# A change to a kernel

A Trainium2 kernel in Tile. Each change is traced through the code before it is run; then its result is given, and at the end why.

## The inputs

The reference program's inputs, by name, type and shape:

~~~text
L0_attn_src: float32 [4, 1024, 128]
L0_attn_ln1_g: float32 [128]
L0_attn_ln1_b: float32 [128]
L0_attn_ln2_g: float32 [128]
L0_attn_ln2_b: float32 [128]
L0_attn_W1: float32 [128, 512]
L0_attn_b1: float32 [512]
L0_attn_W2: float32 [512, 128]
L0_attn_b2: float32 [128]
L0_ffn_gate_w: float32 [8, 128]
L0_ffn_w1: float32 [8, 512, 128]
L0_ffn_b1: float32 [8, 512]
L0_ffn_w2: float32 [8, 128, 512]
L0_ffn_b2: float32 [8, 128]
L0_ffn_sw1: float32 [512, 128]
L0_ffn_sb1: float32 [512]
L0_ffn_sw2: float32 [128, 512]
L0_ffn_sb2: float32 [128]
L0_c: float32 [4, 128]
L0_wmod: float32 [128, 768]
~~~

## The kernel

This version passes the check below. Parts that the changes do not touch are left out, as marked.

~~~python
from contextlib import ExitStack
import concourse.bass as bass
import concourse.tile as tile
from concourse import mybir
from concourse._compat import with_exitstack
from concourse.masks import make_identity
F32 = mybir.dt.float32
BF16 = mybir.dt.bfloat16
I32 = mybir.dt.int32
AF = mybir.ActivationFunctionType
ALU = mybir.AluOpType
AX = mybir.AxisListType
P = 128
D = 128
B, S = 4, 1024
H, DH = 16, 8
W = 32
QT_N = 64
F = 512
NF = F // P
E = 8
BT = 4
GR = 256
SOON = 5
NSOON = (2 * 512 * SOON - E * (GR - 1)) // GR
REST = 2 * 4096 - NSOON * GR
NBIG = (REST // P - E) // 2
NSMALL = REST // P + E - 1 - 2 * NBIG
NLATE = NBIG + NSMALL
NG = NSOON + NLATE
LIST = 4096 + GR
ROWS = E * LIST + E * GR
WROW = F + NF * D + NF
TPB = S // P
NT = B * TPB
NBLK = NT // BT
LATE = NBLK - 3
EPS = 1e-5
MASKED = -1e9
# ... lines 40 to 58 left out
):
    nc = tc.nc
    cp = ctx.enter_context(tc.tile_pool(name="const", bufs=1))
    def const(name, shape, dtype=F32):
        return cp.tile(shape, dtype, tag=name, name=name)
    one = ctx.enter_context(tc.tile_pool(name="one", bufs=1))
    two = ctx.enter_context(tc.tile_pool(name="two", bufs=2))
    small = ctx.enter_context(tc.tile_pool(name="small", bufs=3))
# ... lines 67 to 69 left out
    def load_x(b, half):
        t0 = b * TPB + half * BT
        nc.sync.dma_start(xr[:, t0 : t0 + BT, :], x_v[b][:, half * BT : (half + 1) * BT, :])
    load_x(0, 0)
    ct = two.tile([P, B], F32, tag="yg", name="ct", bufs=3)
    nc.sync.dma_start(ct, c_t)
    wm = two.tile([P, 6 * D], F32, tag="ex", name="wm", bufs=3)
# ... lines 77 to 83 left out
    psb = ctx.enter_context(tc.tile_pool(name="psb", bufs=3, space=bass.MemoryType.PSUM))
    pss = ctx.enter_context(tc.tile_pool(name="pss", bufs=1, space=bass.MemoryType.PSUM))
    shared_bank = ctx.enter_context(tc.tile_pool(name="psq", bufs=1, space=bass.MemoryType.PSUM)).tile(
        [P, 512], F32, tag="shared", name="shared_bank"
    )
    engines = mybir.EngineType
# ... lines 90 to 94 left out
    def bank(name, shape=None):
        return pss.tile(shape or [P, 512], F32, tag="bank", name=name)
    def bcast(v, n=BT):
        return v.unsqueeze(1).to_broadcast([P, n, D])
    ones_p = const("ones_p", [P, P], BF16)
    tri_p = const("tri_p", [P, P], BF16)
    nc.vector.memset(ones_p, 1.0)
    def warm(n):
        for k in range(n):
            nc.tensor.matmul(
                shared_bank, lhsT=ones_p, rhs=ones_p.unsqueeze(1).to_broadcast([P, BT, P]),
                start=True, stop=True,
            )
    warm(14)
    ident_gate = const("ident_gate", [P, D + E])
    ident, gate = ident_gate[:, 0:D], ident_gate[:, D : D + E]
# ... lines 111 to 113 left out
    scb = one.tile([P, BT * P], F32, tag="x1t", name="scb").rearrange("p (b q) -> p b q", q=P)
# ... lines 115 to 123 left out
    SUB, PARTS, SPAN = 16, 3, 3 * W
    RQ = SUB + PARTS
    near = const("near", [P, 3, SPAN], BF16)
    far = const("far", [P, 8, P], BF16)
    def mask_rows(rows, first):
        for sign in (1, -1):
            nc.gpsimd.affine_select(
                out=rows, in_=rows, pattern=[[sign * first, rows.shape[1]], [-sign, rows.shape[2]]],
                compare_op=ALU.is_ge, fill=MASKED, base=W, channel_multiplier=sign,
            )
    def make_near():
        nc.gpsimd.memset(near[0:32, :, :], 0.0)
        mask_rows(near[0:32, :, :], 32)
    def make_far():
        nc.gpsimd.memset(far[0:32, :, :], 1.0)
        nc.gpsimd.memset(far[0:SUB, :, :], 0.0)
        mask_rows(far[0:SUB, :, :], SUB)
    def to_groups(rows):
        for g in range(1, 4):
            nc.sync.dma_start(rows[32 * g : 32 * (g + 1), :, :], rows[0:32, :, :])
    DV = DH + 1
    v9s = [const(f"v9{i}", [P, TPB, H // 2, 3, DV]) for i in range(2)]
    def of_heads(v9, t):
        return v9[:, t, :, 0:3:2, 0:DH]
    tri = const("tri", [P, E, E])
    npads = [const(f"npad{i}", [P, 4, P], BF16) for i in range(2)]
    hot = two.tile([P, SUB], F32, tag="yg", name="hot", bufs=3)
    nc.vector.tensor_reduce(hot, ident.rearrange("p (b r) -> p r b", r=SUB), AX.X, ALU.max)
    h2t = const("h2t", [P, NT * P])
    SETS = 8
    lists = tc.dram_tile([ROWS, D + 2], F32, name="lists")
    results = tc.dram_tile([2 * NT * P + (E + 2) * SETS * P, D], F32, name="results")
    list_of = const("list_of", [P, E])
    place_of = const("place_of", [P, NT])
    blanks = [
        two.tile([P, SETS, D + 2], F32, tag="wg", name=f"blank{k}", bufs=4) for k in range(3)
    ]
    def whole(rows):
        return rows.bitcast(I32)
    def make_blank(k):
        nc.gpsimd.memset(blanks[k], 0.0)
    def make_lists():
        nc.gpsimd.tensor_scalar(half_b2, half_b2, 0.5, None, ALU.mult)
        make_blank(0)
        nc.gpsimd.affine_select(
            out=tri_p, in_=ones_p, pattern=[[1, P]], compare_op=ALU.is_gt,
            fill=0.0, base=0, channel_multiplier=-1,
        )
        nc.gpsimd.iota(
            list_of, pattern=[[LIST, E]], base=0, channel_multiplier=0,
            allow_small_or_imprecise_dtypes=True,
        )
        nc.gpsimd.iota(
            place_of, pattern=[[2 * BT * P, NBLK], [1, BT]], base=0, channel_multiplier=2 * BT,
            allow_small_or_imprecise_dtypes=True,
        )
    def clear_lists(e):
        blank = blanks[e % 3]
        nc.gpsimd.iota(
            whole(blank)[:, :, D + 1], pattern=[[1, SETS]], base=2 * NT * P + e * SETS * P,
            channel_multiplier=SETS,
        )
        r0 = min(e, E) * LIST + max(e - E, 0) * SETS * P
        end = r0 + (LIST if e < E else SETS * P)
        while r0 < end:
            n = min(SETS, (end - r0) // P)
            nc.sync.dma_start(
                lists[r0 : r0 + n * P, :].rearrange("(p n) c -> p n c", n=n), blank[:, 0:n, :]
            )
            r0 += n * P
    make_near()
    to_groups(near)
    make_far()
    g1 = const("g1", [P, D])
    nc.sync.dma_start(g1, ln1_g.partition_broadcast(P))
    b1f = const("b1f", [P, D])
    nc.sync.dma_start(b1f, ln1_b.partition_broadcast(P))
    fb2 = two.tile([P, D], F32, tag="xt", name="fb2")
    nc.sync.dma_start(fb2, ffb2.partition_broadcast(P))
    gb2 = two.tile([P, 2, D], F32, tag="yg", name="gb2", bufs=3)
    nc.sync.dma_start(gb2[:, 0, :], ln2_g.partition_broadcast(P))
    nc.sync.dma_start(gb2[:, 1, :], ln2_b.partition_broadcast(P))
    f1 = const("f1", [P, F])
    nc.sync.dma_start(f1, ffw1)
    f2 = const("f2", [P, NF, D])
    nc.sync.dma_start(f2, ffw2.rearrange("(c p) d -> p c d", p=P))
    fb1 = const("fb1", [P, NF])
    nc.sync.dma_start(fb1, ffb1)
    nc.sync.dma_start(gate, gate_t)
    for b in range(1, B):
        load_x(b, 0)
        load_x(b, 1)
    half_b2 = const("half_b2", [P, D])
    nc.sync.dma_start(half_b2, b2[E].partition_broadcast(P))
    ws = const("ws", [P, WROW])
    nc.sync.dma_start(ws, wcat[E * P : (E + 1) * P, :])
    to_groups(far)
    stats = {}
    BY_SCALAR = "b"
    def measure(src, tag):
        st = small.tile([P, BT, 6], F32, tag="st", name=f"st_{tag}")
        mv = small.tile([P, BT, 2], F32, tag="mv", name=f"mv_{tag}")
        rs = small.tile([P, BT], F32, tag="rs", name=f"rs_{tag}")
# ... lines 227 to 233 left out
        if tag[0] in BY_SCALAR:
            nm = small.tile([P, BT], F32, tag="nmean", name=f"nm_{tag}")
# ... lines 236 to 238 left out
    def apply(dst, src, tag):
        mv, rs, nm = stats.pop(tag)
        for t in range(BT):
            if nm is not None:
                nc.scalar.activation(
                    dst[:, t, :], src[:, t, :], AF.Identity,
                    bias=nm[:, t : t + 1], scale=rs[:, t : t + 1],
                )
                continue
            nc.vector.tensor_scalar(
                dst[:, t, :], src[:, t, :], mv[:, t, 0:1], rs[:, t : t + 1], ALU.subtract, ALU.mult
            )
    def wide_bank(name):
        return psb.tile([P, 2, 512], F32, tag="big", name=name)[:, 0, :]
    def turned(dst, src, scale, shift, name, space=bank):
        pt = space(name)
        for t in range(BT):
            nc.tensor.transpose(pt[:, t * P : (t + 1) * P], src[:, t, :], ident)
        nc.scalar.activation(dst, pt, AF.Identity, bias=shift, scale=scale)
    modt = const("modt", [P, 4, B])
    mod = const("mod", [P, B, 3, D])
    early = one.tile([P, NF * BT * P], F32, tag="hf", name="early")
    early = early.rearrange("p (s b a d) -> p s b a d", s=2, b=B, d=D)
    raw, signs = early[:, 0, :, :, :], early[:, 1, :, :, :]
    def modulation_columns():
        pm = bank("pmt")
        for k, a in enumerate((0, 1, 3, 4)):
            nc.tensor.matmul(
                pm[:, k * B : (k + 1) * B], lhsT=wm[:, a * D : (a + 1) * D], rhs=sc,
                start=True, stop=True,
            )
        pm = pm[:, 0 : 4 * B].rearrange("p (k b) -> p k b", b=B)
        nc.vector.tensor_copy(modt, pm)
        for k in (1, 3):
            nc.vector.tensor_scalar(modt[:, k, :], modt[:, k, :], 1.0, None, ALU.add)
    def modulation_rows():
        pm = psb.tile([P, B, 2, D], F32, tag="big", name="pmr")
        for b in range(B):
            for k, a in enumerate((2, 5)):
                nc.tensor.matmul(
                    pm[:, b, k, :], lhsT=scb[:, b, :], rhs=wm[:, a * D : (a + 1) * D],
                    start=True, stop=True, skip_group_check=True,
                )
        return pm
    def modulation_raw(pm):
        nc.scalar.activation(raw, pm, AF.Copy, scale=4.0)
    def modulation_signs():
        nc.vector.tensor_scalar(signs, raw, 0.0, 0.5, ALU.is_ge, ALU.subtract)
    def modulation_sizes():
        nc.vector.tensor_tensor(raw, raw, signs, ALU.mult)
    def modulation_gates():
        for k, dst in ((1, mod[:, :, 2, :]), (0, raw[:, :, 0, :])):
            nc.vector.scalar_tensor_tensor(
                dst, raw[:, :, k, :], 0.5, signs[:, :, k, :], ALU.max, ALU.mult
            )
    def modulation_maps():
        for k in range(2):
            g = gb2[:, k, :].unsqueeze(1).to_broadcast([P, B, D])
            nc.vector.tensor_tensor(mod[:, :, k, :], raw[:, :, 0, :], g, ALU.mult)
    heads = {}
    normed = {}
    def half_of(b, half):
        t0 = b * TPB + half * BT
        return xr[:, t0 : t0 + BT, :]
    def measure_x(b, half):
        measure(half_of(b, half), f"a{b}_{half}")
    def apply_x(b, half):
        if (b, half) == (0, 1):
            n4 = two.tile([P, BT, D], F32, tag="y", name="n4_0_1")
        else:
            n4 = one.tile([P, BT, D], F32, tag="n4", name=f"n4_{b}_{half}")
        apply(n4, half_of(b, half), f"a{b}_{half}")
        normed[b, half] = n4
    def keys(b, half):
        if half == 0:
            heads[b] = (
                two.tile([P, S], F32, tag="kt", name=f"kt{b}"),
                two.tile([P, 4, S], F32, tag="ks", name=f"ks{b}"),
                two.tile([P, 2 * TPB - 2, H // 2, 3, DV], F32, tag="win", name=f"win{b}"),
            )
        kt, ks, _ = heads[b]
# ... lines 320 to 324 left out
    def spread_keys(b, half, j):
        kt, ks, _ = heads[b]
        cols = slice(half * BT * P, (half + 1) * BT * P)
        if j < 2:
            nc.vector.tensor_scalar(ks[:, j, cols], kt[:, cols], blk[:, j : j + 1], None, ALU.mult)
        else:
            nc.scalar.activation(ks[:, j, cols], kt[:, cols], AF.Copy, scale=blk[:, j : j + 1])
# ... lines 332 to 351 left out
    def window(t, qi):
        return min(max(t * P + qi * QT_N - W, 0), S - P)
    def offset(t, qi):
        return (t * P + qi * QT_N - window(t, qi)) // W
    nms, nqs, exps, pos = {}, {}, {}, {}
    def scores(i):
        b, t = divmod(i, TPB)
        kt, ks, _ = heads[b]
        ps = [psb.tile([P, 2, 512], F32, tag="big", name=f"s_{i}_{gp}") for gp in range(2)]
# ... lines 361 to 368 left out
        for to, rows, q0, k0 in tiles:
# ... lines 370 to 376 left out
        for to, rows, q0, k0 in tiles:
# ... lines 378 to 383 left out
    def peaks(i):
        nm = small.tile([P, H], F32, tag="nm", name=f"nm{i}")
        ps = scored.pop(i)
        for gp in range(2):
            nc.vector.tensor_reduce(
                nm[:, 8 * gp : 8 * gp + 8].rearrange("p (g j) -> p g j", g=2),
                ps[gp][:, :, 0 : 4 * SPAN].rearrange("p g (j k) -> p g j k", k=SPAN),
                AX.X, ALU.max, negate=True,
            )
        maxes[i] = nm
    small_done, scored, maxes, spare = {}, {}, {}, {}
    def parts_of(i):
        nm = maxes.pop(i)
        parts = npads[i % 2].rearrange("p j (g r) -> p r g j", r=32)[:, SUB:RQ, :, :]
        rest = small.tile([P, H], F32, tag="rest", name=f"rest{i}")
        by_group = lambda v: v.rearrange("p (g j) -> p g j", j=4)
        nc.gpsimd.tensor_copy(parts[:, 0, :, :], by_group(nm))
        nc.gpsimd.tensor_tensor(by_group(rest), by_group(nm), parts[:, 0, :, :], ALU.subtract)
        nc.gpsimd.tensor_copy(parts[:, 1, :, :], by_group(rest))
        nc.gpsimd.tensor_tensor(
            parts[:, 2, :, :], by_group(rest), parts[:, 1, :, :], ALU.subtract
        )
    def maxima(i):
        if i + 1 < NT:
            pq = spare.pop(i + 1)
        else:
            pq = psb.tile([P, 2, 512], F32, tag="big", name="pq")[:, :, 4 * SPAN : 512]
        pq = pq.bitcast(BF16)
        for j in range(4):
            half = slice(j % 2 * P, (j % 2 + 1) * P)
            nc.tensor.transpose(pq[:, j // 2, half], npads[i % 2][:, j, :], identb)
        nqs[i] = two.tile([P, 4, P], BF16, tag="nq", name=f"nq{i}")
        nc.scalar.copy(nqs[i].rearrange("p (a j) q -> p a (j q)", a=2), pq)
    def exponentials(i):
        b, t = divmod(i, TPB)
        kt, ks, _ = heads[b]
        nq = nqs.pop(i)
        ps = [psb.tile([P, 2, 4, 2, QT_N], F32, tag="big", name=f"st_{i}_{gp}") for gp in range(2)]
# ... lines 422 to 445 left out
    def evaluate(i, gp):
        ex = two.tile([P, 2, 4, 2, QT_N], F32, tag="ex", name=f"ex_{i}_{gp}", bufs=3)
        nc.scalar.activation(ex, exps[i][gp], AF.Exp)
        exps[i, gp] = ex
    blocks = {}
    def values(i):
# ... lines 452 to 469 left out
        pos[i] = one.tile([P, 2, P], F32, tag="ot", name=f"ot{i}")
        nc.scalar.copy(pos[i], o)
    def turn_values(i):
# ... lines 473 to 479 left out
        if i % BT == 0:
            blocks[i // BT] = two.tile([P, BT, D], F32, tag="y", name=f"y{i // BT}")
        y = blocks[i // BT][:, i % BT, :].rearrange("p (h s d) -> p h s d", s=2, d=DH)
        rd = small.tile([P, H // 2, 2], F32, tag="rd", name=f"rd{i}")
# ... lines 484 to 488 left out
    kept = {}
    def x_of(m):
        return xr[:, m * BT : (m + 1) * BT, :]
    def mod_of(m, k):
        return mod[:, m * BT // TPB, k, :]
    def measure_y(m):
        measure(blocks[m], f"b{m}")
    def apply_y(m):
        x1 = two.tile([P, BT, D], F32, tag="x1", name=f"x1_{m}")
        apply(x1, blocks.pop(m), f"b{m}")
        kept[m] = (x1,)
    def turn(m, space=bank):
        (x1,) = kept[m]
        x1t = one.tile([P, BT * P], F32, tag="x1t", name=f"x1t_{m}")
        turned(x1t, x1, g1t, b1t, f"px1_{m}", space)
        by = nc.vector if m == NBLK - 1 else nc.gpsimd
        by.tensor_tensor(x1, x1, bcast(g1), ALU.mult)
        by.tensor_tensor(x1, x1, bcast(b1f), ALU.add)
        by.tensor_tensor(x_of(m), x_of(m), bcast(mod_of(m, 1)), ALU.add)
        hf = one.tile([P, NF, BT * P], F32, tag="hf", name=f"hf_{m}")
        kept[m] = x1, x1t, hf
    def widen(m, c):
        x1, x1t, hf = kept[m]
        pf = bank(f"pf{m}_{c}")
        nc.tensor.matmul(pf, lhsT=f1[:, c * P : (c + 1) * P], rhs=x1t, start=True, stop=True)
        nc.scalar.activation(hf[:, c, :], pf, AF.Relu, bias=fb1[:, c : c + 1])
    def widen_pair(m, c0):
        _, x1t, hf = kept[m]
        pf = psb.tile([P, 2, BT * P], F32, tag="big", name=f"pf{m}_{c0}")
        for c in range(2):
            w = f1[:, (c0 + c) * P : (c0 + c + 1) * P]
            nc.tensor.matmul(pf[:, c, :], lhsT=w, rhs=x1t, start=True, stop=True)
        for c in range(2):
            bias = fb1[:, c0 + c : c0 + c + 1]
            nc.scalar.activation(hf[:, c0 + c, :], pf[:, c, :], AF.Relu, bias=bias)
    def narrow(m, space=bank):
        x1, _, hf = kept[m]
        pg = space(f"pg{m}").rearrange("p (t d) -> p t d", d=D)
        for t in range(BT):
            for c in range(NF):
                nc.tensor.matmul(
                    pg[:, t, :], lhsT=hf[:, c, t * P : (t + 1) * P], rhs=f2[:, c, :],
                    start=c == 0, stop=c == NF - 1,
                )
        kept[m] = x1, pg
    def add_ff(m):
        x1, pg = kept[m]
        nc.vector.tensor_tensor(x1, x1, pg, ALU.add)
    def measure_ff(m):
        measure(kept[m][0], f"c{m}")
    def apply_ff(m):
        x1, _ = kept[m]
        mv, _, _ = stats[f"c{m}"]
        for t in range(BT):
            nc.vector.scalar_tensor_tensor(
                x1[:, t, :], x1[:, t, :], mv[:, t, 0:1], mod_of(m, 0), ALU.subtract, ALU.mult
            )
    def add_x(m):
        _, rs, _ = stats.pop(f"c{m}")
        x1, xs = kept[m][0], x_of(m)
        for t in range(BT):
            nc.vector.scalar_tensor_tensor(
                xs[:, t, :], x1[:, t, :], rs[:, t : t + 1], xs[:, t, :], ALU.mult, ALU.add
            )
        measure(xs, f"d{m}")
    def apply_x2(m):
        apply(kept[m][0], x_of(m), f"d{m}")
    def turn_again(m, space=bank):
        x1, _ = kept.pop(m)
        b = m * BT // TPB
        turned(
            h2t[:, m * BT * P : (m + 1) * BT * P], x1, modt[:, 3, b : b + 1], modt[:, 2, b : b + 1],
            f"ph{m}", space,
        )
    routing = {}
    def corner(name):
        return shared_bank
    def take_rows(m, t0=0, n=2):
        if t0 == 0:
            listed[m] = [
                two.tile([P, BT, D + size], F32, tag=f"row{k}", name=f"row{m}_{k}")
                for k, size in enumerate((E, 2))
            ]
        if n == BT:
            pt = psb.tile([P, 2, 512], F32, tag="big", name=f"pl{m}")
# ... lines 574 to 581 left out
        row = listed[m][0][:, t0 : t0 + n, :]
        nc.vector.tensor_copy(row.rearrange("p (b t) c -> p b t c", t=2), pt)
        routing[m] = listed[m][0][:, :, D : D + E]
    def second_rows(m):
        nc.scalar.copy(listed[m][1][:, :, 0:D], listed[m][0][:, :, 0:D])
    def start_route(m):
        lg = routing[m]
        mx = small.tile([P, BT], F32, tag="mx", name=f"mx{m}")
        nc.vector.tensor_reduce(mx, lg, AX.X, ALU.max, negate=True)
        pr = small.tile([P, BT, E], F32, tag="pr", name=f"pr{m}")
        nc.vector.tensor_tensor(pr, lg, mx.unsqueeze(2).to_broadcast([P, BT, E]), ALU.add)
        routing[m] = pr
    def route_exp(m):
        nc.scalar.activation(routing[m], routing[m], AF.Exp)
    def route(m):
        pr = routing[m]
        sm = small.tile([P, BT], F32, tag="sm", name=f"sm{m}")
# ... lines 599 to 602 left out
        other, own = pr.unsqueeze(2).to_broadcast(four), pr.unsqueeze(3).to_broadcast(four)
        gt = small.tile(four, BF16, tag="gt", name=f"gt{m}", bufs=1)
        eq = small.tile(four, BF16, tag="eq", name=f"eq{m}", bufs=1)
# ... lines 606 to 609 left out
        rk = small.tile([P, BT, E], F32, tag="rk", name=f"rk{m}")
        nc.vector.tensor_reduce(rk, gt, AX.X, ALU.add)
        mine = small.tile([P, BT, E], BF16, tag="mine", name=f"mine{m}", bufs=2)
        nc.vector.tensor_scalar(mine, rk, 2.0, None, ALU.is_lt)
        upto = small.tile([P, BT + 1, E], BF16, tag="upto", name=f"upto{m}", bufs=2)
# ... lines 615 to 623 left out
    def count(m, space=bank):
        _, _, mine = routing[m]
        both = space(f"pc{m}")
        pc = both[:, 0 : BT * E]
        flat = lambda v: v.rearrange("p t e -> p (t e)")
        nc.tensor.matmul(pc, lhsT=tri_p, rhs=flat(mine), start=True, stop=False)
        nc.tensor.matmul(pc, lhsT=ones_p, rhs=flat(counted[m][:, 0:BT, :]), start=False, stop=True)
        if m in (SOON - 1, NBLK - 1):
            pn = both[:, BT * E : (BT + 1) * E]
            nc.tensor.matmul(pn, lhsT=ones_p, rhs=counted[m][:, BT, :], start=True, stop=True)
            mapped.append(pn)
        routing[m] = (*routing[m], pc.rearrange("p (t e) -> p t e", e=E))
    def locate(m):
        rk, pr, _, pc = routing[m]
        at_row = small.tile([P, BT, E], F32, tag="at_row", name=f"at_row{m}")
        nc.vector.tensor_tensor(
            at_row, pc, list_of.unsqueeze(1).to_broadcast([P, BT, E]), ALU.add
        )
        routing[m] = rk, pr, at_row
    def address(m):
        rk, pr, at_row = routing.pop(m)
        rowf = small.tile([P, 2, BT], F32, tag="rowf", name=f"rowf{m}")
        rowi = small.tile([P, 2, BT], I32, tag="rowi", name=f"rowi{m}")
        for k in range(2):
            row = listed[m][k]
            for v, dst in ((at_row, rowf[:, k, :]), (pr, row[:, :, D])):
                own = small.tile([P, BT, E], F32, tag="own", name=f"own{m}_{k}")
                nc.vector.scalar_tensor_tensor(own, rk, float(k), v, ALU.is_equal, ALU.mult)
                nc.vector.tensor_reduce(dst, own, AX.X, ALU.add)
            nc.vector.tensor_scalar(
                whole(row)[:, :, D + 1], place_of[:, m * BT : (m + 1) * BT], float(k * BT), None,
                ALU.add,
            )
        nc.vector.tensor_copy(rowi, rowf)
        listed[m] = listed[m], rowi
    sent = []
    def alone(inst, group, why):
        tc.declare_no_dep(inst, group=group, reason=why)
        tc.add_to_no_dep_group(group, inst)
    between = const("between", [P, 1])
    def apart():
        nc.gpsimd.memset(between, 0.0)
    def send_one(m, t, k, i=None, part=None):
        rows2, rowi = listed[m]
        apart()
        go_out = nc.gpsimd.indirect_dma_start(
            out=lists, out_offset=bass.IndirectOffsetOnAxis(ap=rowi[:, k, t : t + 1], axis=0),
            in_=rows2[k][:, t, 0 : D + 2], in_offset=None,
        )
        alone(go_out.ins, "lists", "every row of the lists is written by one token")
        sent.append(go_out.ins)
        mark = small_done.get((part, i if part == "s" else i and i - 2))
        if mark is not None:
            tc.add_manual_dep(
                go_out.ins, mark.ins.name,
                mybir.DependencyInfo(mybir.DependencyClass.Sync, mybir.DependencyReason.DATA),
                reason="no scatter beside TensorE's small products",
            )
    def send(m, t):
        for k in range(2):
            if (t, k) in unsent.get(m, [(t, k)]):
                send_one(m, t, k)
    order, smalls = [(k, 2) for k in range(NSOON)], 0
# ... lines 687 to 693 left out
    def start_map():
        big = two.tile([P, 2 * BT * P], F32, tag="ex", name="map", bufs=3)
        steps, names = big[:, 0:48], big[:, 48 : 48 + E + 1]
        number, ahead = big[:, 64 : 64 + NLATE], big[:, 96 : 96 + NLATE]
        for v, by, base in (
            (steps[:, 0:32], P, 0), (steps[:, 32:48], GR, P), (names, 1, 0),
            (number[:, 0:NBIG], 1, 0), (number[:, NBIG:NLATE], 1, 0),
            (ahead[:, 0:NBIG], GR, 0), (ahead[:, NBIG:NLATE], P, 0),
        ):
# ... lines 703 to 708 left out
        mapped.append((big, steps, names, number, ahead))
    def in_front(pairs, first, sums):
        nc.vector.tensor_tensor(sums, tri, pairs.unsqueeze(1).to_broadcast([P, E, E]), ALU.mult)
        nc.vector.tensor_reduce(first, sums, AX.X, ALU.add)
    def spread(big, own, whose, names, origins, ahead, to):
        n = own.shape[1]
        nc.vector.tensor_tensor(
# ... lines 716 to 733 left out
        first, last = big[:, 168 : 168 + E], big[:, 184 : 184 + E]
        used, base = big[:, 312 : 312 + E], big[:, 320 : 320 + E]
# ... lines 736 to 752 left out
        own = big[:, 456 : 456 + NSOON * E].rearrange("p (g e) -> p g e", e=E)
# ... lines 754 to 761 left out
    def rest():
        pn, big = mapped.pop(), mapped[0][0]
        nc.vector.tensor_tensor(big[:, 128 : 128 + E], pn, big[:, 312 : 312 + E], ALU.subtract)
    def make_map():
        ((big, steps, names, number, ahead),) = mapped
        n, base = big[:, 128 : 128 + E], big[:, 320 : 320 + E]
# ... lines 768 to 775 left out
        sums = big[:, 328 : 328 + 2 * E * E].rearrange("p (k e j) -> p k e j", k=2, j=E)
        taken = big[:, 152 : 152 + 2 * E].rearrange("p (k e) -> p k e", k=2)
        first = big[:, 168 : 168 + 2 * E].rearrange("p (k e) -> p k e", k=2)
        last = big[:, 184 : 184 + 2 * E].rearrange("p (k e) -> p k e", k=2)
# ... lines 780 to 795 left out
        for k, own in enumerate(kinds):
            size = [P, own.stop - own.start, E]
            nc.vector.tensor_tensor(
                done[:, own, :], last[:, k, :].unsqueeze(1).to_broadcast(size),
                number[:, own].unsqueeze(2).to_broadcast(size), ALU.is_le,
            )
# ... lines 802 to 804 left out
        for k, size in enumerate((GR, P)):
            nc.vector.scalar_tensor_tensor(
                origin[:, k, 0:E], first[:, k, :], float(-size), base, ALU.mult, ALU.add
            )
        nc.vector.scalar_tensor_tensor(
            origin[:, 1, 0:E], taken[:, 0, :], float(GR), origin[:, 1, 0:E], ALU.mult, ALU.add
        )
        nc.vector.tensor_scalar(
            origin[:, :, E], last[:, :, E - 1], float(-P), float(E * LIST), ALU.mult, ALU.add
        )
        own = big[:, 456 : 456 + NLATE * (E + 1)].rearrange("p (g e) -> p g e", e=E + 1)
        spread(
            big, own, whose, names, [(kinds[k], origin[:, k, :]) for k in range(2)], ahead, begins
        )
    fetched = {}
    def after(get, others):
        for inst in others:
            tc.add_manual_dep(
                get.ins, inst.name,
                mybir.DependencyInfo(mybir.DependencyClass.Sync, mybir.DependencyReason.DATA),
                reason="the rows of the lists are there",
            )
    def fetch(g):
        k, n = order[g]
        table = begins_soon if g < NSOON else begins
        row = nc.sync.value_load(table[0:1, 0, k : k + 1], min_val=0, max_val=ROWS - n * P)
        whose = nc.sync.value_load(table[0:1, 1, k : k + 1], min_val=0, max_val=(E - 1) * P)
        def weights_of():
            wg = two.tile([P, WROW], F32, tag="wg", name=f"wg{g}", bufs=4)
            return wg, nc.sync.dma_start(wg, wcat[bass.ds(whose, P), :])
        if g == 0:
            wg, get = weights_of()
            after(get, sent[: 2 * BT * SOON])
        xg = two.tile([P, 2, D + 2], F32, tag="xg", name=f"xg{g}", bufs=6)[:, 0:n, :]
        get = nc.sync.dma_start(
            xg, lists[bass.ds(row, n * P), :].rearrange("(p j) c -> p j c", p=P)
        )
        if g < NSOON:
            alone(get.ins, "lists", "a whole group of rows gets no other rows")
        elif g == NSOON:
            after(get, sent)
        if g > 0:
            wg, _ = weights_of()
        fetched[g] = xg, wg
    turned_rows, hidden = {}, {}
    def turn_rows(g):
        xg, _ = fetched[g]
        n = order[g][1]
        pt = shared_bank[:, 0 : n * P]
        for j in range(n):
            nc.tensor.transpose(pt[:, j * P : (j + 1) * P], xg[:, j, 0:D], ident)
        xt = two.tile([P, GR], F32, tag="xt", name=f"xt{g}")[:, 0 : n * P]
        nc.scalar.copy(xt, pt)
        turned_rows[g] = xt
    def group_up(g):
        _, wg = fetched[g]
        xt = turned_rows.pop(g)
        n = order[g][1]
        hg = two.tile([P, NF, GR], F32, tag="win", name=f"hg{g}")[:, :, 0 : n * P]
        ph = psb.tile([P, NF, GR], F32, tag="big", name=f"ph{g}")[:, :, 0 : n * P]
# ... lines 865 to 872 left out
    arrived, biases = [], []
    def load_biases():
        biases.append(two.tile([P, E * D], F32, tag="ex", name="biases", bufs=3))
        nc.sync.dma_start(biases[0], b2[0:E, :].rearrange("e d -> (e d)").partition_broadcast(P))
    def group_down(g):
        xg, wg = fetched.pop(g)
        hg = hidden.pop(g)
        n = order[g][1]
        py = bank(f"pyg{g}", [P, GR // P, D])
        for j in range(n):
            for c in range(NF):
                nc.tensor.matmul(
                    py[:, j, :], lhsT=hg[:, c, j * P : (j + 1) * P],
                    rhs=wg[:, F + c * D : F + (c + 1) * D], start=c == 0, stop=c == NF - 1,
                )
        yg = two.tile([P, GR // P, D], F32, tag="yg", name=f"yg{g}", bufs=3)
        k = order[g][0]
        at = nc.vector.value_load(
            (begins_soon if g < NSOON else begins)[0:1, 1, k : k + 1], min_val=0, max_val=(E - 1) * P
        )
        nc.vector.tensor_tensor(
            yg[:, 0:n, :], py[:, 0:n, :],
            biases[0][:, bass.ds(at, D)].unsqueeze(1).to_broadcast([P, n, D]), ALU.add,
        )
        for j in range(n):
            nc.vector.scalar_tensor_tensor(
                yg[:, j, :], yg[:, j, :], xg[:, j, D : D + 1], half_b2, ALU.mult, ALU.add
            )
        places = small.tile([P, 2, BT], I32, tag="rowi", name=f"places{g}")
        for j in range(n):
            to = places[:, 0, j : j + 1]
            nc.gpsimd.tensor_copy(to, whole(xg)[:, j, D + 1 : D + 2])
            go_out = nc.gpsimd.indirect_dma_start(
                out=results, out_offset=bass.IndirectOffsetOnAxis(ap=to, axis=0),
                in_=yg[:, j, :], in_offset=None,
            )
            alone(go_out.ins, "results", "a result has a place of its own, or one nobody reads")
            arrived.append(go_out.ins)
    read_back = {}
    def read(m, parts=1):
        if m == 0:
            read_back[0] = two.tile([P, 4, 2, BT, D], F32, tag="ks", name="back0")
        if m < 4:
            back = read_back[0][:, m, :, :, :]
        else:
            back = two.tile([P, 2, BT, D], F32, tag="wg", name=f"back{m}", bufs=4)
        n = 2 * BT * P
        rows = results[m * n : (m + 1) * n, :].rearrange("(p k t) d -> p k t d", k=2, t=BT)
        for i in range(parts):
            own = slice(i * BT // parts, (i + 1) * BT // parts)
            get = nc.sync.dma_start(back[:, :, own, :], rows[:, :, own, :])
            if m == 0 and i == 0:
                for inst in arrived:
                    tc.add_manual_dep(
                        get.ins, inst.name,
                        mybir.DependencyInfo(
                            mybir.DependencyClass.Sync, mybir.DependencyReason.DATA
                        ),
                        reason="all results are there",
                    )
        read_back[m, "own"] = back
    def store(m, own):
        b, half = divmod(m, TPB // BT)
        nc.sync.dma_start(
            out_v[b][:, half * BT + own.start : half * BT + own.stop, :], x_of(m)[:, own, :]
        )
    def add_pair(m):
        y = read_back[m, "own"]
        nc.gpsimd.tensor_tensor(y[:, 0, :, :], y[:, 0, :, :], y[:, 1, :, :], ALU.add)
        paired.add(m)
    paired = set()
    def combine(m, parts=1):
        b = m * BT // TPB
        y = read_back[m, "own"]
        n = BT // parts
        for i in range(parts):
            own = slice(i * n, (i + 1) * n)
            y0, y1, xs = y[:, 0, own, :], y[:, 1, own, :], x_of(m)[:, own, :]
            if m not in paired:
                nc.vector.tensor_tensor(y0, y0, y1, ALU.add)
            if m in sums:
                nc.vector.tensor_tensor(y0, y0, sums[m][:, own, :], ALU.add)
            nc.vector.tensor_tensor(y0, y0, bcast(mod[:, b, 2, :], n), ALU.mult)
            nc.vector.tensor_tensor(xs, xs, y0, ALU.add)
            store(m, own)
    def combine_on_top(m, parts):
        y = read_back[m, "own"]
        py = sums.pop(m)
        for k in range(2):
            nc.tensor.matmul(
                py.rearrange("p t d -> p (t d)"), lhsT=ident,
                rhs=y[:, k, :, :].rearrange("p t d -> p (t d)"),
                start=False, stop=k == 1, skip_group_check=True,
            )
        n = BT // parts
        for i in range(parts):
            own = slice(i * n, (i + 1) * n)
            y0, xs = y[:, 0, own, :], x_of(m)[:, own, :]
            nc.vector.tensor_tensor(y0, py[:, own, :], bcast(mod_of(m, 2), n), ALU.mult)
            nc.vector.tensor_tensor(xs, xs, y0, ALU.add)
            store(m, own)
    def up(m):
        if m < LATE:
            hg = two.tile([P, NF, BT * P], F32, tag="ks", name=f"hs{m}")
        elif m == NBLK - 1:
            hg = one.tile([P, NF, BT * P], F32, tag="hf", name=f"hs{m}")
        else:
            if m == LATE:
                hidden["late"] = two.tile([P, 2, NF, BT * P], F32, tag="ks", name="hs_late")
            hg = hidden["late"][:, m - LATE, :, :]
        for c0 in range(0, NF, 2):
            ph = psb.tile([P, 2, BT * P], F32, tag="big", name=f"phs{m}_{c0}")
            for c in range(c0, c0 + 2):
                nc.tensor.matmul(
                    ph[:, c - c0, :], lhsT=ws[:, c * P : (c + 1) * P],
                    rhs=h2t[:, m * BT * P : (m + 1) * BT * P], start=True, stop=True,
                )
            for c in range(c0, c0 + 2):
                b = F + NF * D + c
                nc.scalar.activation(
                    hg[:, c, :], ph[:, c - c0, :], AF.Gelu, bias=ws[:, b : b + 1]
                )
        hidden[m, "shared"] = hg
    sums = {}
    def down(m, space=bank):
        hg = hidden.pop((m, "shared"))
        py = space(f"py{m}").rearrange("p (t d) -> p t d", d=D)
        for t in range(BT):
            for c in range(NF):
                nc.tensor.matmul(
                    py[:, t, :], lhsT=hg[:, c, t * P : (t + 1) * P],
                    rhs=ws[:, F + c * D : F + (c + 1) * D],
                    start=t == 0 and c == 0, stop=c == NF - 1, skip_group_check=True,
                )
        sums[m] = py
    def settle(m):
        py = sums.pop(m)
        acc = two.tile([P, BT, D], F32, tag="y", name=f"acc{m}")
        nc.vector.tensor_tensor(acc, py, bcast(mod_of(m, 2)), ALU.mult)
        nc.vector.tensor_tensor(x_of(m), x_of(m), acc, ALU.add)
    places = {}
    def at(i, place, f, *args):
        places.setdefault((i, place), []).append(lambda: f(*args))
    at(0, "B", apply_x, 0, 1)
    at(3, "C", make_lists)
# ... lines 1018 to 1026 left out
    for b in range(1, B):
        i = (b - 1) * TPB
        for half in range(2):
            at(max(i + 1 + 4 * half, 2), "A", measure_x, b, half)
# ... lines 1031 to 1035 left out
    SENDS = ((0, 0), (0, 3), (1, 2), (2, 0))
    unsent = {}
    for m in range(NBLK):
# ... lines 1039 to 1054 left out
        at(q + 16, "A", start_route, m)
        at(q + (17 if m < 4 else 16), "b", route_exp, m)
        at(q + 17, "B", route, m)
        at(q + 17, "c", second_rows, m)
# ... lines 1059 to 1063 left out
        i, left = q + 19, [(t, k) for t in range(BT) for k in range(2)]
        while left and i < NT + 3:
            for part, n in zip("se", SENDS[i % 4]):
                for t, k in left[:n]:
# ... lines 1068 to 1070 left out
        unsent[m] = left
    for e in range(E + 2):
        at(4 + 6 * e // 5, "C", clear_lists, e)
        if e < 2:
            at(4 + 6 * e // 5, "C", make_blank, e + 1)
    measure_x(0, 0)
    modulation_columns()
    pmr = modulation_rows()
# ... lines 1079 to 1094 left out
    nc.gpsimd.affine_select(
        out=tri, in_=tri, pattern=[[1, E], [-1, E]], compare_op=ALU.is_gt,
        fill=0.0, base=0, channel_multiplier=0,
    )
    at(1, "A", warm, 4)
    at(1, "w", warm, 6)
    at(2, "w", warm, 2)
    for i in range(NT + 3):
        def go(place):
            for f in places.pop((i, place), ()):
                f()
        now, before = 0 <= i - 3 < NT, 0 <= i - 2 < NT
# ... lines 1107 to 1133 left out
    def post(n=1):
        for _ in range(min(n, len(queue))):
            send_one(*queue.pop(0))
    queue = [(m, t, k) for m in range(NBLK - 3) for t, k in unsent[m]]
    def place(m):
        locate(m)
        if m == NBLK - 1:
            rest()
        address(m)
        queue.extend((m, t, k) for t, k in unsent[m])
    work = [0, -1, NSOON]
    def fetch_some():
        while work[0] < min(work[1] + 4 + (work[1] < 0), work[2]):
            fetch(work[0])
            work[0] += 1
    def fetch_soon():
        post(2 * BT * SOON - len(sent))
        load_biases()
        fetch_some()
    def fetch_late():
        post(len(queue))
        work[2] = NG
        fetch_some()
    def group():
        g = work[1]
        if g < 0:
# ... lines 1160 to 1256 left out
    post()
    group()
    fetch_late()
    group()
    settle(3)
    group()
    post()
    group()
    down(4, wide_bank)
    settle(4)
    post()
    while work[1] < NG:
        group()
    for m in range(NBLK):
        read(m, 2 if m == 0 else 1)
    up(5)
    up(6)
    down(5)
    up(7)
    down(6, corner)
    combine(0, 2)
    combine(1)
    for m in range(2, 7):
        add_pair(m)
    down(7, wide_bank)
    for m in range(2, 7):
        combine(m)
    combine_on_top(7, 2)
def kernel(**inputs):
    import concourse.bacc as bacc
    import numpy as np
    from concourse.bass_utils import run_bass_kernel_spmd
    a = {k: np.asarray(v) for k, v in inputs.items()}
    attn = lambda k: a["L0_attn_" + k]
    ffn = lambda k: a["L0_ffn_" + k]
    w1 = np.concatenate([ffn("w1"), ffn("sw1")[None]]).transpose(0, 2, 1)
    w2 = np.concatenate([ffn("w2"), ffn("sw2")[None]]).transpose(0, 2, 1)
    b1 = np.concatenate([ffn("b1"), ffn("sb1")[None]])
    split = lambda v: v.reshape(E + 1, NF, P, -1).transpose(0, 2, 1, 3).reshape((E + 1) * P, -1)
    given = {
        "x": attn("src"),
        "ln1_g": attn("ln1_g"),
        "ln1_b": attn("ln1_b"),
        "ln2_g": attn("ln2_g"),
        "ln2_b": attn("ln2_b"),
        "ffw1": attn("W1"),
        "ffb1": attn("b1").reshape(NF, P).T,
        "ffw2": attn("W2"),
        "ffb2": attn("b2"),
        "gate_t": ffn("gate_w").T,
        "wcat": np.concatenate([w1.reshape((E + 1) * P, F), split(w2), split(b1)], axis=1),
        "b2": np.concatenate([ffn("b2"), ffn("sb2")[None]]),
        "c_t": a["L0_c"].T,
        "wmod": a["L0_wmod"],
    }
    nc = bacc.Bacc("TRN2", target_bir_lowering=False, num_devices=1)
    arrays, args = {}, []
    for name, v in given.items():
        v = np.ascontiguousarray(v)
        arrays[f"in_{name}"] = v
        args.append(
            nc.dram_tensor(f"in_{name}", v.shape, mybir.dt.from_np(v.dtype), kind="ExternalInput").ap()
        )
    args.append(nc.dram_tensor("out_0", (B, S, D), F32, kind="ExternalOutput").ap())
    with tile.TileContext(nc) as tc:
        adaln_layer(tc, *args)
    r = run_bass_kernel_spmd(nc, [arrays], core_ids=[0])
    return r.results[0]["out_0"]
~~~

## The check

Each version is built for the chip and then run in the instruction-level simulator with its race detector on. The run must end, and the outputs must be finite and agree with the reference within bounds. A version can fail by a data race, a semaphore race, a deadlock, NaN or inf, wrong values, a read of memory that it has not written, or a refusal by the build. The simulator fills memory that was never written with NaN and refuses most reads of bytes that still belong to an earlier tile. Tile gives a tile its slot at its first write; tiles of one tag take their slots in the order in which the code first writes them, while other ready work may be reordered; a deadlock over slots is found when the kernel is built.

## Change 1, to the kernel above

~~~diff
--- before.py
+++ after.py
@@ -152,19 +152,18 @@
     h2t = const("h2t", [P, NT * P])
     SETS = 8
     lists = tc.dram_tile([ROWS, D + 2], F32, name="lists")
-    results = tc.dram_tile([2 * NT * P + (E + 2) * SETS * P, D], F32, name="results")
+    results = tc.dram_tile([NT * P + SETS * P, D], F32, name="results")
     list_of = const("list_of", [P, E])
     place_of = const("place_of", [P, NT])
-    blanks = [
-        two.tile([P, SETS, D + 2], F32, tag="wg", name=f"blank{k}", bufs=4) for k in range(3)
-    ]
+    blank = two.tile([P, SETS, D + 2], F32, tag="wg", name="blank", bufs=4)
     def whole(rows):
         return rows.bitcast(I32)
-    def make_blank(k):
-        nc.gpsimd.memset(blanks[k], 0.0)
     def make_lists():
         nc.gpsimd.tensor_scalar(half_b2, half_b2, 0.5, None, ALU.mult)
-        make_blank(0)
+        nc.gpsimd.memset(blank, 0.0)
+        nc.gpsimd.iota(
+            whole(blank)[:, :, D + 1], pattern=[[1, SETS]], base=NT * P, channel_multiplier=SETS
+        )
         nc.gpsimd.affine_select(
             out=tri_p, in_=ones_p, pattern=[[1, P]], compare_op=ALU.is_gt,
             fill=0.0, base=0, channel_multiplier=-1,
@@ -174,15 +173,10 @@
             allow_small_or_imprecise_dtypes=True,
         )
         nc.gpsimd.iota(
-            place_of, pattern=[[2 * BT * P, NBLK], [1, BT]], base=0, channel_multiplier=2 * BT,
+            place_of, pattern=[[BT * P, NBLK], [1, BT]], base=0, channel_multiplier=BT,
             allow_small_or_imprecise_dtypes=True,
         )
     def clear_lists(e):
-        blank = blanks[e % 3]
-        nc.gpsimd.iota(
-            whole(blank)[:, :, D + 1], pattern=[[1, SETS]], base=2 * NT * P + e * SETS * P,
-            channel_multiplier=SETS,
-        )
         r0 = min(e, E) * LIST + max(e - E, 0) * SETS * P
         end = r0 + (LIST if e < E else SETS * P)
         while r0 < end:
@@ -191,6 +185,14 @@
                 lists[r0 : r0 + n * P, :].rearrange("(p n) c -> p n c", n=n), blank[:, 0:n, :]
             )
             r0 += n * P
+    cleared = []
+    def clear_results():
+        for r0 in range(0, NT * P + SETS * P, SETS * P):
+            put = nc.sync.dma_start(
+                results[r0 : r0 + SETS * P, :].rearrange("(p n) c -> p n c", n=SETS),
+                blank[:, :, 0:D],
+            )
+            cleared.append(put.ins)
     make_near()
     to_groups(near)
     make_far()
@@ -650,10 +652,7 @@
                 own = small.tile([P, BT, E], F32, tag="own", name=f"own{m}_{k}")
                 nc.vector.scalar_tensor_tensor(own, rk, float(k), v, ALU.is_equal, ALU.mult)
                 nc.vector.tensor_reduce(dst, own, AX.X, ALU.add)
-            nc.vector.tensor_scalar(
-                whole(row)[:, :, D + 1], place_of[:, m * BT : (m + 1) * BT], float(k * BT), None,
-                ALU.add,
-            )
+            nc.vector.tensor_copy(whole(row)[:, :, D + 1], place_of[:, m * BT : (m + 1) * BT])
         nc.vector.tensor_copy(rowi, rowf)
         listed[m] = listed[m], rowi
     sent = []
@@ -817,12 +816,12 @@
             big, own, whose, names, [(kinds[k], origin[:, k, :]) for k in range(2)], ahead, begins
         )
     fetched = {}
-    def after(get, others):
+    def after(get, others, why="the rows of the lists are there"):
         for inst in others:
             tc.add_manual_dep(
                 get.ins, inst.name,
                 mybir.DependencyInfo(mybir.DependencyClass.Sync, mybir.DependencyReason.DATA),
-                reason="the rows of the lists are there",
+                reason=why,
             )
     def fetch(g):
         k, n = order[g]
@@ -899,78 +898,43 @@
                 yg[:, j, :], yg[:, j, :], xg[:, j, D : D + 1], half_b2, ALU.mult, ALU.add
             )
         places = small.tile([P, 2, BT], I32, tag="rowi", name=f"places{g}")
+        last = arrived[-1] if arrived else cleared
+        mine = []
         for j in range(n):
-            to = places[:, 0, j : j + 1]
-            nc.gpsimd.tensor_copy(to, whole(xg)[:, j, D + 1 : D + 2])
+            nc.gpsimd.tensor_copy(places[:, 0, j : j + 1], whole(xg)[:, j, D + 1 : D + 2])
             go_out = nc.gpsimd.indirect_dma_start(
-                out=results, out_offset=bass.IndirectOffsetOnAxis(ap=to, axis=0),
-                in_=yg[:, j, :], in_offset=None,
-            )
-            alone(go_out.ins, "results", "a result has a place of its own, or one nobody reads")
-            arrived.append(go_out.ins)
-    read_back = {}
+                out=results,
+                out_offset=bass.IndirectOffsetOnAxis(ap=places[:, 0, j : j + 1], axis=0),
+                in_=yg[:, j, :], in_offset=None, compute_op=ALU.add,
+            )
+            alone(go_out.ins, "results", "a group's rows are of different tokens")
+            after(go_out, last, "the group before is added")
+            mine.append(go_out.ins)
+        arrived.append(mine)
+    read_back = []
     def read(m, parts=1):
         if m == 0:
-            read_back[0] = two.tile([P, 4, 2, BT, D], F32, tag="ks", name="back0")
-        if m < 4:
-            back = read_back[0][:, m, :, :, :]
-        else:
-            back = two.tile([P, 2, BT, D], F32, tag="wg", name=f"back{m}", bufs=4)
-        n = 2 * BT * P
-        rows = results[m * n : (m + 1) * n, :].rearrange("(p k t) d -> p k t d", k=2, t=BT)
+            read_back.append(two.tile([P, NBLK, BT, D], F32, tag="ks", name="back"))
+        rows = results[m * BT * P : (m + 1) * BT * P, :].rearrange("(p t) d -> p t d", t=BT)
         for i in range(parts):
             own = slice(i * BT // parts, (i + 1) * BT // parts)
-            get = nc.sync.dma_start(back[:, :, own, :], rows[:, :, own, :])
+            get = nc.sync.dma_start(read_back[0][:, m, own, :], rows[:, own, :])
             if m == 0 and i == 0:
-                for inst in arrived:
-                    tc.add_manual_dep(
-                        get.ins, inst.name,
-                        mybir.DependencyInfo(
-                            mybir.DependencyClass.Sync, mybir.DependencyReason.DATA
-                        ),
-                        reason="all results are there",
-                    )
-        read_back[m, "own"] = back
+                after(get, arrived[-1], "all results are there")
     def store(m, own):
         b, half = divmod(m, TPB // BT)
         nc.sync.dma_start(
             out_v[b][:, half * BT + own.start : half * BT + own.stop, :], x_of(m)[:, own, :]
         )
-    def add_pair(m):
-        y = read_back[m, "own"]
-        nc.gpsimd.tensor_tensor(y[:, 0, :, :], y[:, 0, :, :], y[:, 1, :, :], ALU.add)
-        paired.add(m)
-    paired = set()
-    def combine(m, parts=1):
-        b = m * BT // TPB
-        y = read_back[m, "own"]
+    def combine(m, parts=1, last=True):
+        y = read_back[0][:, m, :, :]
         n = BT // parts
         for i in range(parts):
             own = slice(i * n, (i + 1) * n)
-            y0, y1, xs = y[:, 0, own, :], y[:, 1, own, :], x_of(m)[:, own, :]
-            if m not in paired:
-                nc.vector.tensor_tensor(y0, y0, y1, ALU.add)
-            if m in sums:
-                nc.vector.tensor_tensor(y0, y0, sums[m][:, own, :], ALU.add)
-            nc.vector.tensor_tensor(y0, y0, bcast(mod[:, b, 2, :], n), ALU.mult)
-            nc.vector.tensor_tensor(xs, xs, y0, ALU.add)
-            store(m, own)
-    def combine_on_top(m, parts):
-        y = read_back[m, "own"]
-        py = sums.pop(m)
-        for k in range(2):
-            nc.tensor.matmul(
-                py.rearrange("p t d -> p (t d)"), lhsT=ident,
-                rhs=y[:, k, :, :].rearrange("p t d -> p (t d)"),
-                start=False, stop=k == 1, skip_group_check=True,
-            )
-        n = BT // parts
-        for i in range(parts):
-            own = slice(i * n, (i + 1) * n)
-            y0, xs = y[:, 0, own, :], x_of(m)[:, own, :]
-            nc.vector.tensor_tensor(y0, py[:, own, :], bcast(mod_of(m, 2), n), ALU.mult)
-            nc.vector.tensor_tensor(xs, xs, y0, ALU.add)
-            store(m, own)
+            nc.vector.tensor_tensor(y[:, own, :], y[:, own, :], bcast(mod_of(m, 2), n), ALU.mult)
+            nc.vector.tensor_tensor(x_of(m)[:, own, :], x_of(m)[:, own, :], y[:, own, :], ALU.add)
+            if last:
+                store(m, own)
     def up(m):
         if m < LATE:
             hg = two.tile([P, NF, BT * P], F32, tag="ks", name=f"hs{m}")
@@ -1005,11 +969,16 @@
                     start=t == 0 and c == 0, stop=c == NF - 1, skip_group_check=True,
                 )
         sums[m] = py
-    def settle(m):
+    def settle(m, parts=1, last=False):
         py = sums.pop(m)
         acc = two.tile([P, BT, D], F32, tag="y", name=f"acc{m}")
-        nc.vector.tensor_tensor(acc, py, bcast(mod_of(m, 2)), ALU.mult)
-        nc.vector.tensor_tensor(x_of(m), x_of(m), acc, ALU.add)
+        n = BT // parts
+        for i in range(parts):
+            own = slice(i * n, (i + 1) * n)
+            nc.vector.tensor_tensor(acc[:, own, :], py[:, own, :], bcast(mod_of(m, 2), n), ALU.mult)
+            nc.vector.tensor_tensor(x_of(m)[:, own, :], x_of(m)[:, own, :], acc[:, own, :], ALU.add)
+            if last:
+                store(m, own)
     places = {}
     def at(i, place, f, *args):
         places.setdefault((i, place), []).append(lambda: f(*args))
@@ -1071,8 +1040,7 @@
         unsent[m] = left
     for e in range(E + 2):
         at(4 + 6 * e // 5, "C", clear_lists, e)
-        if e < 2:
-            at(4 + 6 * e // 5, "C", make_blank, e + 1)
+    at(16, "C", clear_results)
     measure_x(0, 0)
     modulation_columns()
     pmr = modulation_rows()
@@ -1276,12 +1244,14 @@
     down(6, corner)
     combine(0, 2)
     combine(1)
-    for m in range(2, 7):
-        add_pair(m)
+    settle(5)
+    for m in range(2, 6):
+        combine(m)
+    combine(7, last=False)
+    settle(6)
+    combine(6)
     down(7, wide_bank)
-    for m in range(2, 7):
-        combine(m)
-    combine_on_top(7, 2)
+    settle(7, 4, True)
 def kernel(**inputs):
     import concourse.bacc as bacc
     import numpy as np
~~~

### Trace

1. The diff in order, a line each.
   - `results` shrinks from two places per token to `[NT * P + SETS * P, D]`.
   - One `blank` (tag `wg`) replaces three, and its iota moves into `make_lists`.
   - `place_of` becomes one place per token.
   - `clear_lists` loses its iota; `clear_results` is new and fills `cleared`.
   - `address` copies `place_of` into column D+1 for both k.
   - `after` gains a reason argument.
   - `group_down` scatters with `compute_op=ALU.add` behind the group before, and `arrived` becomes a list of lists.
   - `read` fills one `back` tile of tag `ks`; `add_pair` and `combine_on_top` go; `combine` no longer adds PSUM.
   - `settle` gains parts and stores; the tail is reordered.

2. Addresses. With NT = 4*8 = 32, `results` has 4096 + 1024 = 5120 rows. The iota gives `m*512 + 4*p + t`, 0 to 4095. `read` takes rows `m * BT * P` onward as `"(p t) d -> p t d"`, so partition p and t meet row m*512 + 4p + t. The two agree. In `address`, `nc.vector.tensor_copy(whole(row)[:, :, D + 1], place_of[...])` converts F32 [128, 4] into an I32 view of the same shape. Values below 2^24 are exact.

3. Does an accumulate read uninitialised DRAM? `clear_results` runs r0 = 0, 1024, 2048, 3072, 4096: five DMAs of 1024 rows, ending at exactly 5120. Its source is `blank[:, :, 0:D]`, shape [128, 8, 128], zeroed by `nc.gpsimd.memset(blank, 0.0)`; the iota touches only column D+1. The clearing is written at i = 16, blank at i = 3. The first group needs the maps of block SOON-1 = 4, whose tokens begin at tile 16 and whose count comes later still, so `cleared` is full when group 0 is written. `after(go_out, last, ...)` with `last = cleared` makes group 0 wait for all five. The dummy rows are zero too.

4. Are indices unique inside one DMA? The Trainium skill's DMA page says a repeated index keeps only one addend. A real token occurs once in an expert's list. For blanks, `LIST` = 4352 is cleared in chunks of 8, 8, 8, 8 and 2 sets.
   - In a whole chunk the place is 4096 + offset % 1024, distinct over any 256 consecutive rows.
   - In the two-set chunk it is 4096 + 8p + j, also distinct.
   - For a group across offset 4096 starting at 3968, the first half gives 896 to 1023 and the second 8p + j for p up to 63, at most 505.

   So no repeat occurs, and the j = 0 and j = 1 DMAs of a group do not meet either.

5. Could different groups add to the same row at once? The same page warns that an accumulate reads and later writes its destination, and that a shared queue is not a substitute for waiting on the earlier DMA's semaphore. A token's two experts lie in different groups. `last = arrived[-1] if arrived else cleared` is taken before `mine` is filled, and each j gets Sync edges to every DMA of the previous group. Group 0 waits for cleared, group 1 for group 0, group 42 for group 41. The completion waits chain, so group g is behind all earlier ones. `alone` removes automatic edges within "results"; the explicit edges are added after it. A Sync manual edge between two members of one no-dep group is new in this kernel; nothing printed says it is dropped, but this is the place with least support.

6. Would a row fetched twice now be counted twice? Previously a repeat left the values unchanged, so this needs checking.
   - NSOON = 3080 // 256 = 12; REST = 8192 - 3072 = 5120; NBIG = 16; NSMALL = 40 + 7 - 32 = 15.
   - Tiles of 128 left over number 40 to 47. Their pairs number at least 16, so every big group has real work, and 8 to 15 singles remain.
   - The small origin is moved by `taken[:, 0, :], float(GR)`, past the big groups of that expert.
   - Surplus small groups start at `E * LIST` plus multiples of 128, at most 7*128, which is inside the cleared E*GR rows.

   The printed formulas cover each row once. Parts of `soon_map`, `make_map` and `spread` are left out, so the rest is not shown.

7. Is the DMA legal? The page ties accumulation to the GpSimd path, and `nc.gpsimd.indirect_dma_start` is on it. Source, destination and addend are F32, with no cast. Index `places[:, 0, j : j + 1]` is I32, written by the preceding Pool copy, a tracked edge.

8. Values added. A blank row has gate 0, so it adds `half_b2` to a dummy place that nobody reads. A real token receives two gated results and two halves of the shared bias, as before.

9. Reads. `after(get, arrived[-1], ...)` waits only for group 42's scatters. By step 5 those complete after all the others, so a shorter list suffices. As before, later reads follow on the sync queue behind this wait, and they are ordinary accesses outside the "results" no-dep group.

10. Slots. `back` is [128, 8, 4, 128], 16 KiB per partition, equal to the old `back0` and to `ks`. It takes one of two `ks` slots; `hs_late`, also 16 KiB, takes the other, and hs4 was finished by `down(4, wide_bank)`. `up(7)` uses `hf`. Tag `wg` loses four late `back` tiles; `blank` frees its slot after the i = 16 DMAs, ahead of the group weights that reuse it. No wait cycle appears: a scatter waits only on earlier groups, and late fetches wait on sends that were written earlier.

11. The tail and PSUM. LATE = 5. py5 in `bank` is consumed by `settle(5)`, py6 in `shared_bank` by `settle(6)`, py7 in a `big` tile by `settle(7, 4, True)`. `down` starts once per bank at t = 0, c = 0; per the skill's PSUM page that clears the bank's bits, so later columns overwrite and then accumulate. Removing `combine_on_top` only removes later additions. `acc5`, `acc6`, `acc7` share `y` with two slots, and each ends with its own adds.

12. Is each x written completely before its store? Blocks 0 to 4 rely on their settle; 3 and 4 are printed, 0 to 2 are in left-out lines. Block 5 is settled, then combined and stored in the loop 2 to 5. Block 6 is settled, then combined. Block 7 is combined with `last=False`, then settled in four parts of one t, each stored after its add. All eight blocks are stored once. `bcast(..., 1)` gives [128, 1, 128], matching the slices.

13. Weighing. No certain fault follows. The riskiest new access is the unordered read-modify-write of a token's row by two expert groups; `after(go_out, last, "the group before is added")` closes it. What remains is whether that edge survives between members of one no-dep group, and the left-out map lines. The forecast is that the run ends with matching values.

Verdict before the run: it passes the check (chance of passing: 79 in 100).

### Result

The version failed with a data race.

~~~text
RaceCondition: Single-core race (core 0)
READ(results_134) without proper synchronization with prior op WRITE(results_134) that updates DMASW2_49 to 128, but this READ only waited on DMASW2_49 >= 112. Both are SDMA packets (numbered per (queue, engine) ring, over the whole run, in the order their producers registered them): prior is packet #58 on SWDGE queue 0 (qPoolDynamic) engine 4; current is packet #60 on SWDGE queue 0 (qPoolDynamic) engine 8: different SDMA engines of one queue, and nothing but a waited semaphore orders packets across engines. Remedy: wait the earlier DMA's semaphore before issuing the later one, or keep every p [cut]
Prior Instruction I-6455 :  PL DMACopy wait:S[Pool_49]>=350 out=[dt.float32@results_134_set:[[128, 5120], [1, 128]]] in=[dt.float32@yg3_6438_set:[[256, 128], [1, 128]], dt.int32@places3_6451_set:[[8, 128], [1, 1]], R[Pool_last_index_6453]] queue=qPoolDynamic mode=Copy oob_is_err=True cce_op=AluOpType.add single_packet=False ant_dge_precooked=False  update:S[DMASW2_49]+=16
Current Instruction I-6543 :  PL DMACopy wait:S[Pool_49]>=352 out=[dt.float32@results_134_set:[[128, 5120], [1, 128]]] in=[dt.float32@yg4_6526_set:[[256, 128], [1, 128]], dt.int32@places4_6539_set:[[8, 128], [1, 1]], R[Pool_last_index_6541]] queue=qPoolDynamic mode=Copy oob_is_err=True cce_op=AluOpType.add single_packet=False ant_dge_precooked=False  update:S[DMASW4_49]+=16
~~~

## Trying a fix

The message pairs group 3's scatter I-6455 (yg3, places3), raising DMASW2_49 to 128, with group 4's accumulate I-6543, which reads results_134 having waited on DMASW2_49 only to 112; its remedy is cut. Packets #58 and #60 run on engines 4 and 8. The change wrote `after(go_out, last, ...)`, yet the wait is absent; likely the no-dep group of `alone` also drops explicit edges between members, the doubt of step 5. `fetch(0)` likewise hangs its wait on the weights load, outside "lists". One repair is a waiting instruction outside "results". The Pool copy into `places` fits: its own scatter waits for it (Pool_49>=352). Both j copies get the edge. The other printed `after` calls start at non-members.

~~~diff
--- before.py
+++ after.py
@@ -902,5 +902,8 @@
         mine = []
         for j in range(n):
-            nc.gpsimd.tensor_copy(places[:, 0, j : j + 1], whole(xg)[:, j, D + 1 : D + 2])
+            copied = nc.gpsimd.tensor_copy(
+                places[:, 0, j : j + 1], whole(xg)[:, j, D + 1 : D + 2]
+            )
+            after(copied, last, "the group before is added")
             go_out = nc.gpsimd.indirect_dma_start(
                 out=results,
@@ -909,5 +912,4 @@
             )
             alone(go_out.ins, "results", "a group's rows are of different tokens")
-            after(go_out, last, "the group before is added")
             mine.append(go_out.ins)
         arrived.append(mine)
~~~

Each copy now waits for every scatter of the preceding group, or the five clears, and the scatter waits for its copy through `places`. The completions chain over all 43 groups. No tile or byte is added. Waits point only backward in Pool order, so a cycle is unlikely. The remaining risks are rows counted twice in left-out map lines, values, and a fault in the tail that this race hid. Chance of passing: 82 in 100.

The patched version passed the check.

The pass confirms that waits placed on the Pool copies, outside the no-dep group, order the accumulates; it does not show how Tile discards an edge between two members. The patched version was not run on a chip. The patch cures the fault and keeps the change whole. It gives up the overlap of a group's index copies with the scatters of the group before. The edge on the second copy alone was not tested.

## Why change 1 failed

The rule that decides the case comes from the message and the Trainium skill's DMA page: only a waited semaphore orders packets on different engines, so a shared Pool queue does not help.

A chip can be harmed: the DMA page says a write landing inside another accumulate's read and write is lost, so a token in two overlapping groups can lose an addend. The original kernel also used one "results" group, but each result had a place of its own, or one nobody reads, and was copied, not added.

The trace in hindsight. Step 5 reached the right access and closed it wrongly. It says "Group 0 waits for cleared, group 1 for group 0, group 42 for group 41" and "nothing printed says it is dropped", so the edge was assumed to become a wait although, from group 1 on, both ends were members of "results". Step 13 then treated `after(go_out, last, "the group before is added")` as the closing line.

The printed `fetch` gave a warning beyond its weights load: for g == NSOON, `after(get, sent)` is used on a read that is not exempt. Nowhere does the passing code printed here put a manual edge between two members of one no-dep group.

In step 9, "those complete after all the others" rested on step 5. The patched version keeps that short list, and the waits on the copies restore the chain.

To carry over. When scatters to separate places become accumulates into shared rows, check that any two DMAs of the no-dep group either touch disjoint rows or are ordered through a waited semaphore; do not rely on a manual edge between two members of the same group to bring the order back. If the group stays, put the wait on an instruction outside it that each DMA itself waits for.
